# A change to a kernel

A Trainium2 kernel in Tile for eight cores. Each change is traced through the code before it is run; then its result is given, and at the end why.

## The inputs

From the reference program:

~~~python
kernel_name = 'mk_adj_preln_d4_adj_r2_0ffb12'
~~~

The reference program's inputs, by name, type and shape, before any split over the cores:

~~~text
x: bfloat16 [8, 2048, 128]
adj: bfloat16 [2048, 2048]
L0_gnn_W: bfloat16 [128, 128]
L1_gnn_W: bfloat16 [128, 128]
L1_gnn_a: bfloat16 [256, 1]
L2_gnn_Wg0: bfloat16 [128, 128]
L2_gnn_bg0: bfloat16 [128]
L2_gnn_Wg1: bfloat16 [128, 128]
L2_gnn_bg1: bfloat16 [128]
L2_gnn_Wih: bfloat16 [4, 512, 128]
L2_gnn_Whh: bfloat16 [4, 512, 128]
L2_gnn_bih: bfloat16 [4, 512]
L2_gnn_bhh: bfloat16 [4, 512]
L3_gnn_W1: bfloat16 [256, 128]
L3_gnn_b1: bfloat16 [256]
L3_gnn_g1: bfloat16 [256]
L3_gnn_be1: bfloat16 [256]
L3_gnn_W2: bfloat16 [128, 256]
L3_gnn_b2: bfloat16 [128]
L3_gnn_g2: bfloat16 [128]
L3_gnn_be2: bfloat16 [128]
~~~

## The kernel

This version passes the check below.

~~~python
import concourse.bass as bass
from concourse import masks, mybir
from concourse.libnrt import PhysicalAddress, get_dma_mask_from_physical, logical_to_physical_core_id
BF = mybir.dt.bfloat16
F32 = mybir.dt.float32
ALU = mybir.AluOpType
ACT = mybir.ActivationFunctionType
AX = mybir.AxisListType.X
GRP = [list(range(8))]
EPS = 1e-5
def input_shard_spec():
    return {"x": (("core_a", "core_b", "hbm"), None, None)}
def kernel(tc, ins, outs):
    nc = tc.nc
    V, S_, G_, PE, SY = nc.vector, nc.scalar, nc.gpsimd, nc.tensor, nc.sync
    out = outs[0]
    adj = ins["adj"]
    pid = nc.sync.partition_id()
    with (
        tc.sbuf_pool(name="const", bufs=1) as C,
        tc.sbuf_pool(name="work", bufs=1) as W,
        tc.psum_pool(name="ps", bufs=1) as PS,
    ):
        E1 = tc.sbuf_pool(name="early", bufs=1)
        X = E1.__enter__()
        class Ring:
            def __init__(self, banks):
                self.b, self.i = banks, 0
            def __call__(self, shape, dt, name="rb"):
                k = self.b[self.i % len(self.b)]
                self.i += 1
                return PS.tile(shape, dt, name=name, tag=f"b{k}")
        def bank(i, shape=(128, 512), dt=F32, name="bk"):
            return PS.tile(list(shape), dt, name=name, tag=f"b{i}")
        idn = C.tile([128, 128], BF, name="idn")
        masks.make_identity(nc, idn[:])
        ones = C.tile([128, 128], BF, name="ones")
        V.memset(ones[:], 1.0)
        zeros = C.tile([128, 512], BF, name="zeros")
        V.memset(zeros[:], 0.0)
        mhalf = C.tile([128, 16], F32, name="mhalf")
        V.memset(mhalf[:], -0.5)
        def zstart(ps_ap):
            PE.matmul(ps_ap, lhsT=zeros[:, 0:128], rhs=zeros[:, 0:ps_ap.shape[-1]], start=True, stop=False, skip_group_check=True)
        def after(a, b):
            tc.add_manual_dep(a.ins, b.ins.name, mybir.DependencyInfo(mybir.DependencyClass.NoSync, mybir.DependencyReason.DATA), reason="issue order")
        def throttle(a, b):
            tc.add_manual_dep(a.ins, b.ins.name, mybir.DependencyInfo(mybir.DependencyClass.Sync, mybir.DependencyReason.DATA), reason="few loads in flight")
        SM = X.tile([128, 16, 2048], BF, name="SM")
        AT = C.tile([128, 16, 2048], BF, name="AT")
        xin = X.tile([128, 16, 129], BF, name="xin", tag="xin")
        off = pid * 256
        asl, acol = [], []
        for t in range(2):
            a = X.tile([128, 2048], BF, name=f"asl{t}", tag="pt", bufs=2)
            SY.dma_start(out=a[:], in_=adj[bass.ds(off + t * 128, 128), :])
            asl.append(a)
        for t in range(2):
            a = X.tile([128, 8, 256], BF, name=f"acol{t}", tag="ptp", bufs=2)
            SY.dma_start(out=a[:], in_=adj[t * 1024:(t + 1) * 1024, bass.ds(off, 256)].rearrange("(t p) m -> p t m", p=128))
            acol.append(a)
        w0 = C.tile([128, 128], BF, name="w0")
        w1e = C.tile([128, 130], BF, name="w1e")
        wg0 = C.tile([128, 128], BF, name="wg0")
        wg1 = C.tile([128, 128], BF, name="wg1")
        l3w1 = W.tile([128, 2, 128], BF, name="l3w1")
        l3w2 = W.tile([128, 2, 128], BF, name="l3w2")
        rows = W.tile([64, 128], BF, name="rows")
        V.memset(rows[:], 0.0)
        bgr = C.tile([1, 2, 128], BF, name="bgr")
        bg0b = C.tile([128, 128], BF, name="bg0b")
        dgb = C.tile([128, 16, 1], BF, name="dgb")
        rowlist = [("L1_gnn_a", 2), ("L2_gnn_bg0", 1), ("L2_gnn_bg1", 1), ("L3_gnn_g1", 2), ("L3_gnn_be1", 2),
                   ("L3_gnn_g2", 1), ("L3_gnn_be2", 1), ("L2_gnn_bih", 16), ("L2_gnn_bhh", 16)]
        rpos, r = {}, 0
        small = [(w1e[:, 0:128], ins["L1_gnn_W"][:, :])]
        for nm, n in rowlist:
            src = ins[nm]
            src = src.rearrange("a b -> (a b)") if len(src.shape) == 2 else src[:]
            small.append((rows[r:r + n, :], src.rearrange("(r c) -> r c", c=128)))
            rpos[nm] = r
            r += n
        small += [
            (l3w1[:], ins["L3_gnn_W1"].rearrange("(b q) d -> q b d", q=128)),
            (l3w2[:], ins["L3_gnn_W2"].rearrange("q (b h) -> q b h", b=2)),
            (wg0[:], ins["L2_gnn_Wg0"][:, :]), (wg1[:], ins["L2_gnn_Wg1"][:, :]),
            (bg0b[:], ins["L2_gnn_bg0"][:].unsqueeze(0).to_broadcast([128, 128])),
            (bgr[:, 1, :], ins["L2_gnn_bg1"][:].unsqueeze(0)),
            (dgb[:], bass.AP(adj.tensor if hasattr(adj, "tensor") else adj, 0, [[2049, 128], [2049 * 128, 16], [1, 1]]))]
        S_.dma_start(out=xin[:, :, 0:128], in_=ins["x"][0].rearrange("(t p) f -> p t f", p=128))
        S_.dma_start(out=w0[:], in_=ins["L0_gnn_W"][:, :])
        fly = []
        for k in range(16):
            d = SY.dma_start(out=SM[:, k, :], in_=adj[k * 128:(k + 1) * 128, :])
            if 3 <= k < 9:
                throttle(d, fly[k - 3])
            fly.append(d)
            if k >= 8:
                for d, s in small[(k - 8) * 2:(k - 8) * 2 + 2]:
                    SY.dma_start(out=d, in_=s)
        for d, s in small[16:]:
            SY.dma_start(out=d, in_=s)
        tp = Ring([4, 5, 6, 7])
        dpk = W.tile([128, 2, 4], F32, name="dpk")
        for t in range(2):
            rj = W.tile([128, 2048], BF, name="rj", tag="h")
            S_.activation(rj[:], asl[t][:], ACT.Copy, accum_out=dpk[:, t, 2:3])
        pcs = bank(0, [128, 2], name="pcs")
        for t in range(2):
            for j in range(16):
                PE.matmul(pcs[:, t:t + 1], lhsT=acol[j // 8][:, j % 8, t * 128:(t + 1) * 128], rhs=ones[:, 0:1], start=(j == 0), stop=(j == 15), skip_group_check=True)
        V.tensor_copy(dpk[:, :, 3], pcs[:])
        for t in range(2):
            for hf in range(2):
                p = tp([128, 1024], BF)
                for j in range(8):
                    PE.transpose(p[:, j * 128:(j + 1) * 128], acol[hf][:, j, t * 128:(t + 1) * 128], idn[:])
                ssl = W.tile([128, 1024], BF, name="ssl", tag="zc", bufs=3)
                V.tensor_tensor(ssl[:], p[:], asl[t][:, hf * 1024:(hf + 1) * 1024], ALU.add)
                S_.activation(ssl[:], ssl[:], ACT.Relu, accum_out=dpk[:, t, hf:hf + 1])
        ds = W.tile([128, 2], F32, name="ds")
        e0 = W.tile([128, 2], F32, name="e0")
        pk = W.tile([128, 2, 3], F32, name="pk")
        V.tensor_copy(pk[:, :, 1:3], dpk[:, :, 2:4])
        V.tensor_tensor(ds[:], dpk[:, :, 0], dpk[:, :, 1], ALU.add)
        V.tensor_scalar(e0[:], ds[:], 0.0, 2.0, ALU.is_equal, ALU.mult)
        V.scalar_tensor_tensor(ds[:], ds[:], 1.0, e0[:], ALU.mult, ALU.add)
        V.tensor_scalar(ds[:], ds[:], 0.5, None, ALU.mult)
        G_.tensor_tensor(pk[:, :, 0], ds[:], mhalf[:, 0:2], ALU.pow)
        dd = W.tile([128, 16, 3], F32, name="dd")
        with tc.collective(replica_groups=GRP, shared_outs=[dd[:]], sems=1) as cc:
            (recv,) = cc.sems
            n = cc.remote_dma_broadcast_einops(dd[:].rearrange("p (r t) k -> p r (t k)", r=8), pk[:].rearrange("p t k -> p (t k)"), remote_sem=recv, repeat="R p f -> S p R f")
            got_dd = cc.wait_inc(recv, n, acquire=[dd[:]])
        q = C.tile([128, 16], F32, name="q")
        iq = C.tile([128, 16], F32, name="iq")
        nhq = C.tile([128, 16], F32, name="nhq")
        V.tensor_copy(q[:], dd[:, :, 0])
        V.reciprocal(iq[:], q[:])
        V.tensor_scalar(nhq[:], q[:], -0.5, None, ALU.mult)
        xt = C.tile([128, 16, 128], F32, name="xt")
        def ln_stats(src, ts, rs=None):
            nt = len(ts)
            st = W.tile([128, 4, 6], F32, name="st", tag="st", bufs=2)
            mv = W.tile([128, 4, 2], F32, name="mv", tag="mv", bufs=4)
            if rs is None:
                rs = W.tile([128, 4], F32, name="rs", tag="rs", bufs=4)
            for u, t in enumerate(ts):
                V.bn_stats(st[:, u, :], src[:, t, :])
                V.bn_aggr(mv[:, u, :], st[:, u, :])
            V.tensor_scalar(rs[:, 0:nt], mv[:, 0:nt, 1], EPS, None, ALU.add)
            G_.tensor_tensor(rs[:, 0:nt], rs[:, 0:nt], mhalf[:, 0:nt], ALU.pow)
            return mv, rs
        def ln_nb(mv, rs, nt):
            nb = W.tile([128, 4], F32, name="nb", tag="nb", bufs=4)
            V.tensor_scalar(nb[:, 0:nt], mv[:, 0:nt, 0], -1.0, None, ALU.mult)
            G_.tensor_tensor(nb[:, 0:nt], nb[:, 0:nt], rs[:, 0:nt], ALU.mult)
            return nb
        C4 = [list(range(c * 4, c * 4 + 4)) for c in range(4)]
        h = W.tile([128, 16, 128], BF, name="h", tag="h")
        hw = W.tile([128, 16, 129], BF, name="hw", tag="hb")
        rs0 = W.tile([128, 16], F32, name="rs0")
        xb = Ring([1, 2, 3])
        for c in range(4):
            mv, rs = ln_stats(xin[:, :, 0:128], C4[c], rs0[:, c * 4:c * 4 + 4])
            p = xb([128, 512], BF)
            for u, t in enumerate(C4[c]):
                V.tensor_scalar(h[:, t, :], xin[:, t, 0:128], mv[:, u, 0:1], 0.0, ALU.subtract, ALU.max)
                PE.transpose(p[:, u * 128:(u + 1) * 128], h[:, t, :], idn[:])
            hT = W.tile([128, 512], BF, name="hT", tag="zc", bufs=3)
            V.tensor_copy(hT[:], p[:])
            p = xb([128, 4, 128], F32)
            for u, t in enumerate(C4[c]):
                PE.matmul(p[:, u, :], lhsT=hT[:, u * 128:(u + 1) * 128], rhs=w0[:], start=True, stop=True)
            S_.activation(hw[:, c * 4:c * 4 + 4, 0:128], p[:], ACT.Copy)
        hq = W.tile([128, 16, 128], BF, name="hq", tag="h")
        hd = X.tile([128, 16, 128], BF, name="hd", tag="Gr")
        V.tensor_tensor(nhq[:], nhq[:], rs0[:], ALU.mult)
        V.tensor_tensor(iq[:], iq[:], rs0[:], ALU.mult)
        for t in range(16):
            V.tensor_scalar(hq[:, t, :], hw[:, t, 0:128], nhq[:, t:t + 1], None, ALU.mult)
        acc = [bank(i, name="acc") for i in range(4)]
        for c in range(4):
            zstart(acc[c][:])
        def r3(ap):
            return ap.rearrange("p (j c) -> p j c", c=128)
        def mask_step(k):
            kc = slice(k * 128, (k + 1) * 128)
            V.tensor_scalar(SM[:, 0:k + 1, kc], AT[:, 0:k + 1, kc], 0.0, None, ALU.not_equal)
            if k:
                V.tensor_scalar(SM[:, k, 0:k * 128], AT[:, k, 0:k * 128], 0.0, None, ALU.not_equal)
        cols = C.tile([128, 64], F32, name="cols")
        colsb = C.tile([128, 2], BF, name="colsb")
        w1T = C.tile([128, 256], BF, name="w1T")
        w2T = C.tile([128, 2, 128], BF, name="w2T")
        wT = W.tile([128, 128], BF, name="wT")
        lb = C.tile([128, 16], F32, name="lb")
        wa1 = W.tile([128, 1], F32, name="wa1")
        wa1b = C.tile([128, 128], BF, name="wa1b")
        def weight_prep():
            p = tp([128, 1024], BF)
            for j in range(2):
                PE.transpose(p[:, j * 128:(j + 1) * 128], l3w1[:, j, :], idn[:])
                PE.transpose(p[:, 256 + j * 128:256 + (j + 1) * 128], l3w2[:, j, :], idn[:])
            PE.transpose(p[:, 512:640], w1e[:, 0:128], idn[:])
            PE.transpose(p[:, 640:704], rows[:], idn[0:64, 0:64])
            V.tensor_copy(wT[:], p[:, 512:640])
            V.tensor_copy(cols[:], p[:, 640:704])
            V.tensor_copy(colsb[:], p[:, 640:642])
            V.tensor_copy(w1T[:], p[:, 0:256])
            V.tensor_copy(w2T[:], p[:, 256:512].rearrange("p (b c) -> p b c", b=2))
            a0, a1 = rpos["L2_gnn_bih"], rpos["L2_gnn_bhh"]
            V.tensor_tensor(lb[:], cols[:, a0:a0 + 16], cols[:, a1:a1 + 16], ALU.add)
            p = tp([128, 2], F32)
            PE.matmul(p[:], lhsT=wT[:], rhs=colsb[:], start=True, stop=True)
            V.tensor_copy(w1e[:, 128:129], p[:, 1:2])
            V.tensor_copy(w1e[:, 129:130], p[:, 0:1])
            V.tensor_copy(wa1[:], p[:, 0:1])
            V.tensor_scalar(wa1b[:], ones[:], wa1[:, 0:1], None, ALU.mult)
        POOLK = (2, 3, 4, 5, 6, 7, 8, 9, 10, 11, 12, 13)
        def row_part(k):
            sv = SM[:, k, 0:k * 128]
            V.tensor_scalar(sv, sv, 0.0, None, ALU.max)
            for j in range(k):
                PE.matmul(acc[j // 4][:, (j % 4) * 128:(j % 4) * 128 + 128], lhsT=SM[:, k, j * 128:(j + 1) * 128], rhs=hq[:, k, :], start=False, stop=False, skip_group_check=True)
        for k in range(16):
            kc = slice(k * 128, (k + 1) * 128)
            for hf in range(2):
                p = tp([128, 1024], BF)
                for j in range(8):
                    jj = hf * 8 + j
                    PE.transpose(p[:, j * 128:(j + 1) * 128], SM[:, k, jj * 128:(jj + 1) * 128], idn[:])
                S_.activation(AT[:, hf * 8:hf * 8 + 8, kc], r3(p[:]), ACT.Copy)
                n = min(8, k + 1 - hf * 8)
                if n > 0:
                    sv = SM[:, hf * 8:hf * 8 + n, kc]
                    V.tensor_tensor(sv, r3(p[:, 0:n * 128]), sv, ALU.add)
                    V.tensor_scalar(sv, sv, 0.0, None, ALU.max)
            ak = acc[k // 4][:, (k % 4) * 128:(k % 4) * 128 + 128]
            if k:
                sv = SM[:, k, 0:k * 128]
                ti = (G_ if k in POOLK else V).tensor_tensor(sv, sv, AT[:, k, 0:k * 128], ALU.add)
                if k == POOLK[0]:
                    after(ti, got_dd)
            if k > 1:
                row_part(k - 1)
            for j in range(k + 1):
                PE.matmul(ak, lhsT=SM[:, j, kc], rhs=hq[:, j, :], start=False, stop=False, skip_group_check=True)
            if k == 15:
                row_part(15)
            if k >= 5:
                mask_step(k - 5)
            if 6 <= k < 10:
                c = k - 6
                for t in C4[c]:
                    S_.activation(hd[:, t, :], hw[:, t, 0:128], ACT.Copy, scale=iq[:, t:t + 1])
                PE.matmul(acc[c][:], lhsT=idn[:], rhs=hd[:, c * 4:c * 4 + 4, :], start=False, stop=False, skip_group_check=True)
            if k == 11:
                weight_prep()
        x2 = C.tile([128, 16, 128], F32, name="x2")
        h = W.tile([128, 16, 128], BF, name="h", tag="h")
        Gr = X.tile([128, 2048], BF, name="Gr", tag="Gr")
        JORD = [0, 1, 2, 3, 4, 5, 6, 7, 8, 9, 10, 11, 12, 13, 14, 15]
        ATILES = (1, 5, 9)
        PTILES = (2, 6, 10, 14)
        whf = X.tile([128, len(ATILES), 129], BF, name="whf")
        s12 = W.tile([128, 16, 2], F32, name="s12")
        E2 = W.tile([128, 16], F32, name="E2")
        T2 = W.tile([128, 16], F32, name="T2")
        NT2 = W.tile([128, 16], F32, name="NT2")
        F2 = W.tile([128, 16], F32, name="F2")
        tpb = Ring([4, 5, 6, 7])
        lnv = {}
        def stage_a(c):
            r0 = W.tile([128, 4, 128], BF, name="r0", tag="r0", bufs=2)
            for u in range(4):
                t = c * 4 + u
                S_.activation(r0[:, u, :], acc[c][:, u * 128:(u + 1) * 128], ACT.Relu, scale=q[:, t:t + 1])
            (V if c == 0 else G_).tensor_tensor(xt[:, c * 4:c * 4 + 4, :], xin[:, c * 4:c * 4 + 4, 0:128], r0[:], ALU.add)
            mv, rs = ln_stats(xt, C4[c])
            lnv[c] = (mv, rs, ln_nb(mv, rs, 4))
        def stage_b(c):
            mv, rs, nb = lnv[c]
            p = tpb([128, 512], BF)
            for u, t in enumerate(C4[c]):
                if u % 2:
                    V.tensor_scalar(h[:, t, :], xt[:, t, :], mv[:, u, 0:1], rs[:, u:u + 1], ALU.subtract, ALU.mult)
                else:
                    S_.activation(h[:, t, :], xt[:, t, :], ACT.Relu, scale=rs[:, u:u + 1], bias=nb[:, u:u + 1])
                PE.transpose(p[:, u * 128:(u + 1) * 128], h[:, t, :], idn[:])
            hT = W.tile([128, 512], BF, name="hT", tag="zc", bufs=3)
            V.tensor_scalar(hT[:], p[:], 0.0, None, ALU.max)
            p = tpb([128, 512], F32)
            PE.matmul(p[:], lhsT=wa1b[:], rhs=hT[:], start=True, stop=True)
            S_.activation(Gr[:, c * 512:(c + 1) * 512], p[:], ACT.Exp, scale=0.8)
            pw = []
            for v in range(2):
                p = tpb([128, 2, 256], F32)
                pw.append(p)
                cv = slice(c * 4 + v * 2, c * 4 + v * 2 + 2)
                for u in range(2):
                    w = v * 2 + u
                    PE.matmul(p[:, u, 0:130], lhsT=hT[:, w * 128:(w + 1) * 128], rhs=w1e[:], start=True, stop=True)
                S_.activation(E2[:, cv], p[:, :, 128], ACT.Exp)
                S_.activation(T2[:, cv], p[:, :, 128], ACT.Exp, scale=-0.8)
                S_.activation(F2[:, cv], p[:, :, 128], ACT.Exp, scale=0.2)
            c4 = slice(c * 4, c * 4 + 4)
            V.tensor_copy(whx[:, c4, 128], E2[:, c4])
            for v in range(2):
                t0 = c * 4 + v * 2
                V.tensor_tensor(whx[:, t0:t0 + 2, 0:128], pw[v][:, :, 0:128], E2[:, t0:t0 + 2].unsqueeze(2).to_broadcast([128, 2, 128]), ALU.mult)
                for u in range(2):
                    t = t0 + u
                    if t in ATILES:
                        i = ATILES.index(t)
                        S_.activation(whf[:, i, 0:128], pw[v][:, u, 0:128], ACT.Copy, scale=F2[:, t:t + 1])
                        V.tensor_copy(whf[:, i, 128:129], F2[:, t:t + 1])
                V.tensor_copy(s12[:, t0:t0 + 2, :], pw[v][:, :, 128:130])
            V.tensor_scalar(NT2[:, c4], T2[:, c4], -1.0, None, ALU.mult)
        stage_a(0)
        mask_step(11)
        stage_a(1)
        whx = W.tile([128, 16, 129], BF, name="whx", tag="hb")
        stage_b(0)
        stage_a(2)
        mask_step(12)
        stage_b(1)
        stage_a(3)
        mask_step(13)
        stage_b(2)
        mask_step(14)
        stage_b(3)
        mask_step(15)
        att = [bank(i, [128, 387], name="att") for i in range(6)]
        aview = [att[t // 3][:, (t % 3) * 129:(t % 3) * 129 + 129] for t in range(16)]
        for b in range(6):
            zstart(att[b][:])
        pts = {}
        def prep(j):
            kind = "a" if j in ATILES else "p" if j in PTILES else "d"
            pt = X.tile([128, 2048], BF, name="pt" + kind, tag={"a": "pta", "p": "ptp", "d": "pt"}[kind], bufs=2)
            if kind == "a":
                S_.activation(pt[:], Gr[:], ACT.Relu, bias=NT2[:, j:j + 1])
            else:
                V.tensor_scalar(pt[:], Gr[:], T2[:, j:j + 1], None, ALU.max)
            if kind == "p":
                G_.tensor_tensor(pt[:], pt[:], SM[:, j, :], ALU.mult)
            pts[j] = pt
        def finish_(j):
            pt = pts.pop(j)
            if j in ATILES:
                for t in range(16):
                    PE.matmul(aview[t], lhsT=SM[:, j, t * 128:(t + 1) * 128], rhs=whf[:, ATILES.index(j), :], start=False, stop=False, skip_group_check=True)
            if j not in PTILES:
                V.tensor_tensor(pt[:], pt[:], SM[:, j, :], ALU.mult)
            for t in range(16):
                PE.matmul(aview[t], lhsT=pt[:, t * 128:(t + 1) * 128], rhs=whx[:, j, :], start=False, stop=False, skip_group_check=True)
        order = [j for j in range(16)]
        early = [j for j in order if j in PTILES or j in ATILES]
        dts = [j for j in order if j not in early]
        prep(PTILES[0])
        prep(ATILES[0])
        done_p = done_a = 1
        for j in order:
            if j in dts:
                prep(j)
            if j in ATILES and done_a < len(ATILES):
                prep(ATILES[done_a])
                done_a += 1
            if j == PTILES[done_p - 1] - 1 and done_p < len(PTILES):
                prep(PTILES[done_p])
                done_p += 1
            finish_(j)
        dinv = C.tile([128, 16], F32, name="dinv")
        V.tensor_tensor(dinv[:], dd[:, :, 1], dd[:, :, 2], ALU.add)
        V.scalar_tensor_tensor(dinv[:], dinv[:], 1.0, dgb[:, :, 0], ALU.add, ALU.subtract)
        G_.tensor_tensor(dinv[:], dinv[:], mhalf[:], ALU.pow)
        rd = W.tile([128, 16], F32, name="rd")
        for b in range(6):
            n = min(3, 16 - b * 3)
            V.reciprocal(rd[:, b * 3:b * 3 + n], att[b][:].rearrange("p (t k) -> p t k", k=129)[:, 0:n, 128])
            for u in range(n):
                t = b * 3 + u
                if u == 2:
                    S_.activation(x2[:, t, :], aview[t][:, 0:128], ACT.Copy, scale=rd[:, t:t + 1])
                    G_.tensor_tensor(x2[:, t, :], x2[:, t, :], xt[:, t, :], ALU.add)
                else:
                    V.scalar_tensor_tensor(x2[:, t, :], aview[t][:, 0:128], rd[:, t:t + 1], xt[:, t, :], ALU.mult, ALU.add)
        E1.__exit__(None, None, None)
        E2_ = tc.sbuf_pool(name="late", bufs=1, reuse_waits="tile")
        L = E2_.__enter__()
        AB = [6, 7, 0, 1]
        rg = Ring([2, 3, 4, 5])
        rsb = W.tile([128, 16], BF, name="rsb")
        dinvb = W.tile([128, 16], BF, name="dinvb")
        rsB = L.tile([128, 2048], BF, name="rsB")
        dinvB = L.tile([128, 2048], BF, name="dinvB")
        V.tensor_copy(rsb[:], dd[:, :, 1])
        V.tensor_copy(dinvb[:], dinv[:])
        h = W.tile([128, 16, 128], BF, name="h", tag="h")
        for c in range(4):
            mv, rs = ln_stats(x2, C4[c])
            nb = ln_nb(mv, rs, 4)
            for u, t in enumerate(C4[c]):
                if u % 2:
                    V.tensor_scalar(h[:, t, :], x2[:, t, :], mv[:, u, 0:1], rs[:, u:u + 1], ALU.subtract, ALU.mult)
                    V.tensor_scalar(h[:, t, :], h[:, t, :], 0.0, None, ALU.max)
                else:
                    S_.activation(h[:, t, :], x2[:, t, :], ACT.Relu, scale=rs[:, u:u + 1], bias=nb[:, u:u + 1])
        wihT = L.tile([128, 2048], BF, name="wihT")
        whhT = L.tile([128, 2048], BF, name="whhT")
        wraw = []
        for nm in ("L2_gnn_Wih", "L2_gnn_Whh"):
            src = L.tile([128, 16, 128], BF, name="wraw", tag="wraw", bufs=2)
            SY.dma_start(out=src[:], in_=ins[nm].rearrange("p (g q) h -> q (p g) h", q=128))
            wraw.append(src)
        def lstm_w(i, hf):
            p = rg([128, 1024], BF)
            for j in range(8):
                PE.transpose(p[:, j * 128:(j + 1) * 128], wraw[i][:, hf * 8 + j, :], idn[:])
            S_.activation((wihT, whhT)[i][:, hf * 1024:(hf + 1) * 1024], p[:], ACT.Copy)
        def row_bc(dst, src, c, ring=rg):
            p = ring([128, 512], F32)
            for u in range(4):
                t = c * 4 + u
                PE.matmul(p[:, u * 128:(u + 1) * 128], lhsT=src[:, t:t + 1].to_broadcast([128, 128]), rhs=idn[:], start=True, stop=True)
            S_.activation(dst[:, c * 512:(c + 1) * 512], p[:], ACT.Copy)
        acc = [bank(i, name="acc") for i in AB]
        for m in range(16):
            for c in range(4):
                PE.matmul(acc[c][:], lhsT=h[:, m, :], rhs=AT[:, m, c * 512:(c + 1) * 512], start=(m == 0), stop=(m == 15))
            if 4 <= m < 8:
                row_bc(rsB, rsb, m - 4)
            if 8 <= m < 12:
                lstm_w((m - 8) // 2, m % 2)
        h1 = W.tile([128, 16, 128], BF, name="h1", tag="hb")
        for c in range(4):
            ag = W.tile([128, 512], BF, name="ag", tag="zc" if c % 2 else "r0", bufs=2 + c % 2)
            (S_.activation(ag[:], acc[c][:], ACT.Copy) if c % 2 == 0 else V.tensor_copy(ag[:], acc[c][:]))
            p = rg([128, 4, 128], F32)
            c4 = slice(c * 4, c * 4 + 4)
            for u in range(4):
                t = c * 4 + u
                PE.matmul(p[:, u, :], lhsT=ag[:, u * 128:(u + 1) * 128], rhs=wg0[:], start=True, stop=(c % 2 == 0))
                if c % 2:
                    PE.matmul(p[:, u, :], lhsT=rsB[0:1, t * 128:(t + 1) * 128], rhs=bg0b[0:1, :], start=False, stop=True)
                else:
                    V.scalar_tensor_tensor(h1[:, t, :], bg0b[:], dd[:, t, 1:2], p[:, u, :], ALU.mult, ALU.add)
            if c % 2:
                S_.activation(h1[:, c4, :], p[:], ACT.Relu)
            else:
                V.tensor_scalar(h1[:, c4, :], h1[:, c4, :], 0.0, None, ALU.max)
        hl = L.tile([128, 2048], BF, name="hl")
        LB = [2, 4, 1, 5]
        def l2b(c):
            cs = slice(c * 512, (c + 1) * 512)
            a = bank(LB[c], name="acc")
            for m in range(16):
                PE.matmul(a[:], lhsT=h1[:, m, :], rhs=AT[:, m, cs], start=(m == 0), stop=(m == 15))
            ag = W.tile([128, 512], BF, name="ag", tag="zc", bufs=3)
            V.tensor_copy(ag[:], a[:])
            p = bank(LB[c], name="pm")
            PE.matmul(p[:], lhsT=wg1[:], rhs=ag[:], start=True, stop=False)
            PE.matmul(p[:], lhsT=bgr[:, 1, :], rhs=rsB[0:1, cs], start=False, stop=True)
            V.tensor_scalar(hl[:, cs], p[:], 0.0, None, ALU.max)
        rings = [Ring([6, 7, 0]), Ring([2, 3]), Ring([4, 5])]
        def lstm(pp, lo, hi, half):
            nw = (hi - lo) // pp
            hv = hl[:, lo:lo + nw * pp].rearrange("p (w s) -> p w s", s=pp)
            cst = hprev = None
            for s in range(pp):
                yield s
                g = {}
                for gi in ((0, 2, 3) if s == 0 else (0, 2, 1, 3)):
                    p = rings[half]([128, 512], F32, name="lp")
                    wsl = slice((pp - 1) * 512 + gi * 128, (pp - 1) * 512 + gi * 128 + 128)
                    PE.matmul(p[:, 0:nw], lhsT=wihT[:, wsl], rhs=hv[:, :, s], start=True, stop=(s == 0))
                    if s:
                        PE.matmul(p[:, 0:nw], lhsT=whhT[:, wsl], rhs=hprev[:, 0:nw], start=False, stop=True)
                    gt = L.tile([128, 512], BF, name=f"g{gi}", tag=f"g{gi}{half}", bufs=2)
                    S_.activation(gt[:, 0:nw], p[:, 0:nw], ACT.Tanh if gi == 2 else ACT.Sigmoid,
                                  bias=lb[:, (pp - 1) * 4 + gi:(pp - 1) * 4 + gi + 1])
                    g[gi] = gt
                cn = L.tile([128, 512], BF, name="cn", tag=f"cn{half}", bufs=3)
                V.tensor_tensor(cn[:, 0:nw], g[0][:, 0:nw], g[2][:, 0:nw], ALU.mult)
                if s:
                    V.tensor_tensor(cst[:, 0:nw], cst[:, 0:nw], g[1][:, 0:nw], ALU.mult)
                    V.tensor_tensor(cn[:, 0:nw], cn[:, 0:nw], cst[:, 0:nw], ALU.add)
                cst = cn
                th = L.tile([128, 512], BF, name="th", tag=f"th{half}", bufs=2)
                S_.activation(th[:, 0:nw], cn[:, 0:nw], ACT.Tanh)
                if s == pp - 1:
                    V.tensor_tensor(hv[:, :, s], th[:, 0:nw], g[3][:, 0:nw], ALU.mult)
                else:
                    hprev = L.tile([128, 512], BF, name="hp", tag=f"hp{half}", bufs=2)
                    V.tensor_tensor(hprev[:, 0:nw], th[:, 0:nw], g[3][:, 0:nw], ALU.mult)
        def chain(parts, half):
            for a in parts:
                yield from lstm(*a, half)
        def weave(plan):
            items = []
            for gen, start, end, n in plan:
                items += [(start + (end - start) * i / n, len(items) + i, gen) for i in range(n + 1)]
            for _, _, gen in sorted(items, key=lambda x: x[:2]):
                next(gen, None)
        def jobs(fns):
            for f in fns:
                yield f()
        h3 = W.tile([128, 16, 128], BF, name="h", tag="h")
        a3 = {}
        groups = [[0, 1, 2], [3, 4, 5], [6, 7, 8], [9, 10, 11], [12, 13], [14, 15]]
        xr = Ring([1])
        xe = Ring([1, 3])
        def x3_group(gi):
            ts = groups[gi]
            nt = len(ts)
            p = (xr if gi < 4 else xe)([128, 512], BF)
            for u, t in enumerate(ts):
                PE.transpose(p[:, u * 128:(u + 1) * 128], hl[:, t * 128:(t + 1) * 128], idn[:])
            tsl = slice(ts[0], ts[-1] + 1)
            V.tensor_tensor(x2[:, tsl, :], x2[:, tsl, :], p[:, 0:nt * 128].rearrange("p (u f) -> p u f", f=128), ALU.add)
            mv, rs = ln_stats(x2, ts)
            G_.tensor_tensor(rs[:, 0:nt], rs[:, 0:nt], dinv[:, tsl], ALU.mult)
            nb = ln_nb(mv, rs, nt) if gi >= 4 else None
            for u, t in enumerate(ts):
                if gi < 4 or u == 1:
                    V.tensor_scalar(h3[:, t, :], x2[:, t, :], mv[:, u, 0:1], rs[:, u:u + 1], ALU.subtract, ALU.mult)
                    V.tensor_scalar(h3[:, t, :], h3[:, t, :], 0.0, None, ALU.max)
                else:
                    S_.activation(h3[:, t, :], x2[:, t, :], ACT.Relu, scale=rs[:, u:u + 1], bias=nb[:, u:u + 1])
            if gi == 0:
                for c in range(3):
                    a3[c] = bank(AB[c], name="acc")
            if gi < 4:
                for m in ts:
                    for c in range(3):
                        PE.matmul(a3[c][:], lhsT=h3[:, m, :], rhs=AT[:, m, c * 512:(c + 1) * 512], start=(m == 0), stop=False, skip_group_check=True)
        weave([
            (jobs([lambda c=c: l2b(c) for c in range(4)]), -4, 18, 4),
            (chain([(1, 0, 512), (1, 512, 768), (2, 0, 768), (3, 0, 768), (4, 0, 768)], 0), -1, 42, 11),
            (chain([(1, 768, 1024), (1, 1024, 1536), (2, 768, 1536), (3, 768, 1536), (4, 768, 1536)], 1), 8, 52, 11),
            (chain([(1, 1536, 2048), (2, 1536, 2048), (3, 1536, 2046), (4, 1536, 2048)], 2), 18.1, 60, 10),
            (jobs([lambda c=c: row_bc(dinvB, dinvb, c, xr) for c in range(4)]), 30, 42, 4),
            (jobs([lambda g=g: x3_group(g) for g in range(2)]), 42.1, 44, 2),
            (jobs([lambda g=g: x3_group(g) for g in range(2, 4)]), 52.1, 54, 2),
        ])
        a3[3] = bank(2, name="acc")
        for m in range(12):
            PE.matmul(a3[3][:], lhsT=h3[:, m, :], rhs=AT[:, m, 1536:2048], start=(m == 0), stop=False, skip_group_check=True)
        for g in range(4, 6):
            x3_group(g)
        acc, h = a3, h3
        z = L.tile([128, 2, 2048], BF, name="z")
        st1 = W.tile([128, 2, 4, 6], F32, name="st1")
        for c in range(4):
            cs = slice(c * 512, (c + 1) * 512)
            for m in range(12, 16):
                PE.matmul(acc[c][:], lhsT=h[:, m, :], rhs=AT[:, m, cs], start=False, stop=False, skip_group_check=True)
            for u in range(4):
                PE.matmul(acc[c][:, u * 128:(u + 1) * 128], lhsT=h[:, c * 4 + u, :], rhs=idn[:], start=False, stop=True, skip_group_check=True)
            ag = W.tile([128, 512], BF, name="ag", tag="zc", bufs=3)
            V.tensor_tensor(ag[:], acc[c][:], dinvB[:, cs], ALU.mult)
            for b in range(2):
                p = rg([128, 512], F32)
                PE.matmul(p[:], lhsT=w1T[:, b * 128:(b + 1) * 128], rhs=ag[:], start=True, stop=True)
                V.bn_stats(st1[:, b, c, :], p[:])
                S_.activation(z[:, b, cs], p[:], ACT.Copy)
        x3b = W.tile([128, 16, 128], BF, name="x3b", tag="hb")
        x3T = L.tile([128, 2048], BF, name="x3T")
        for c in range(4):
            G_.tensor_copy(x3b[:, c * 4:c * 4 + 4, :], x2[:, c * 4:c * 4 + 4, :])
            p = rg([128, 512], BF)
            for u in range(4):
                PE.transpose(p[:, u * 128:(u + 1) * 128], x3b[:, c * 4 + u, :], idn[:])
            S_.activation(x3T[:, c * 512:(c + 1) * 512], p[:], ACT.Copy)
        def bn_scale(st, nb_, gname, bname, uid):
            ev = W.tile([128, 8, nb_ * 24], F32, name=f"ev{uid}")
            with tc.collective(replica_groups=GRP, shared_outs=[ev[:]], sems=1) as cc:
                (recv,) = cc.sems
                n = cc.remote_dma_broadcast_einops(ev[:], st[:].rearrange("p b c k -> p (b c k)"), remote_sem=recv, repeat="R p f -> S p R f")
                cc.wait_inc(recv, n, acquire=[ev[:]])
            m2 = W.tile([128, nb_, 2], F32, name=f"m2{uid}")
            e2 = W.tile([128, nb_, 192], F32, name=f"e2{uid}")
            sc = W.tile([128, nb_], F32, name=f"sc{uid}")
            bi = W.tile([128, nb_], F32, name=f"bi{uid}")
            for b in range(nb_):
                V.tensor_copy(e2[:, b, :].rearrange("p (r k) -> p r k", r=8), ev[:, :, b * 24:(b + 1) * 24])
                V.bn_aggr(m2[:, b, :], e2[:, b, :])
            V.tensor_scalar(sc[:], m2[:, :, 1], EPS, None, ALU.add)
            G_.tensor_tensor(sc[:], sc[:], mhalf[:, 0:nb_], ALU.pow)
            g0, b0 = rpos[gname], rpos[bname]
            V.tensor_tensor(sc[:], sc[:], cols[:, g0:g0 + nb_], ALU.mult)
            V.tensor_tensor(bi[:], m2[:, :, 0], sc[:], ALU.mult)
            V.tensor_tensor(bi[:], cols[:, b0:b0 + nb_], bi[:], ALU.subtract)
            return sc, bi
        sc1, bi1 = bn_scale(st1, 2, "L3_gnn_g1", "L3_gnn_be1", "a")
        hz = L.tile([128, 2, 2048], BF, name="hz")
        st2 = W.tile([128, 1, 4, 6], F32, name="st2")
        for c in range(4):
            cs = slice(c * 512, (c + 1) * 512)
            o2 = bank((6, 7, 0, 1)[c], name="o2")
            for b in range(2):
                if b == 0:
                    S_.activation(hz[:, b, cs], z[:, b, cs], ACT.Relu, scale=sc1[:, b:b + 1], bias=bi1[:, b:b + 1])
                else:
                    V.tensor_scalar(hz[:, b, cs], z[:, b, cs], sc1[:, b:b + 1], bi1[:, b:b + 1], ALU.mult, ALU.add)
                    V.tensor_scalar(hz[:, b, cs], hz[:, b, cs], 0.0, None, ALU.max)
                PE.matmul(o2[:], lhsT=w2T[:, b, :], rhs=hz[:, b, cs], start=(b == 0), stop=(b == 1))
            V.bn_stats(st2[:, 0, c, :], o2[:])
        ob = L.tile([128, 16, 128], BF, name="ob")
        x3v = x3T[:].rearrange("f (p t) -> f t p", t=16)
        hzv = hz[:].rearrange("f b (p t) -> f b t p", t=16)
        fin = [rg([128, 4, 128], F32, name="fin") for c in range(4)]
        for c in range(4):
            zstart(fin[c][:].rearrange("p u f -> p (u f)"))
            for u in range(4):
                PE.matmul(fin[c][:, u, :], lhsT=x3v[:, c * 4 + u, :], rhs=idn[:], start=False, stop=False, skip_group_check=True)
        sc2, bi2 = bn_scale(st2, 1, "L3_gnn_g2", "L3_gnn_be2", "b")
        dsc = W.tile([128, 128], BF, name="dsc")
        dbi = W.tile([128, 128], BF, name="dbi")
        w2s = W.tile([128, 2, 128], BF, name="w2s")
        V.tensor_scalar(dsc[:], idn[:], sc2[:, 0:1], None, ALU.mult)
        p = bank(6, [128, 128], name="scb")
        PE.matmul(p[:], lhsT=ones[:], rhs=dsc[:], start=True, stop=True)
        V.tensor_scalar(dbi[:], idn[:], bi2[:, 0:1], None, ALU.mult)
        for b in range(2):
            V.tensor_tensor(w2s[:, b, :], w2T[:, b, :], p[:], ALU.mult)
        for c in range(4):
            for u in range(4):
                PE.matmul(fin[c][:, u, :], lhsT=ones[:], rhs=dbi[:], start=False, stop=False, skip_group_check=True)
        for c in range(4):
            for u in range(4):
                for b in range(2):
                    PE.matmul(fin[c][:, u, :], lhsT=hzv[:, b, c * 4 + u, :], rhs=w2s[:, b, :], start=False, stop=True, skip_group_check=True)
            if c % 2:
                S_.activation(ob[:, c * 4:c * 4 + 4, :], fin[c][:], ACT.Copy)
            else:
                V.tensor_copy(ob[:, c * 4:c * 4 + 4, :], fin[c][:])
        obf = ob[:].rearrange("p t f -> p (t f)")
        halves = [AT[:, 0:4, :].rearrange("p a (b c) -> p (a b) c", c=1024), AT[:, 4:8, :].rearrange("p a (b c) -> p (a b) c", c=1024)]
        def route(src, node, rank):
            home = src - src % 8
            a = logical_to_physical_core_id(home + rank, node, trn_type="TRN2")
            b = logical_to_physical_core_id(home, node, trn_type="TRN2")
            return PhysicalAddress.from_phys(b), get_dma_mask_from_physical(a, b)
        with tc.collective(replica_groups=GRP, shared_outs=[halves[0], halves[1]], sems=2) as cc:
            for arm in tc.SwitchCoreId([mybir.EngineType.Pool]):
                rank = arm.logical % 8
                if rank:
                    to, mask = route(arm.logical, arm.node_id_4, rank)
                    for hf in range(2):
                        cc.remote_dma(halves[hf][:, rank, :], obf[:, hf * 1024:(hf + 1) * 1024], remote_sem=cc.sems[hf],
                                      pid=to.pnc, routing_id=to.rid, dma_engine_mask=mask)
                else:
                    cc.wait_entry_barrier(synchronizes=[halves[0], halves[1]])
                    n = sum(bin(route(arm.logical, arm.node_id_4, r)[1]).count("1") for r in range(1, 8))
                    for hf in range(2):
                        cc.wait_inc(cc.sems[hf], n, acquire=[halves[hf]])
        for hf in range(2):
            for b in range(8):
                src = halves[hf][:, b, :] if b else obf[:, hf * 1024:(hf + 1) * 1024]
                (SY if b % 2 else S_).dma_start(out=out[b].rearrange("(p t) f -> p (t f)", p=128)[:, hf * 1024:(hf + 1) * 1024], in_=src)
        E2_.__exit__(None, None, None)
~~~

## The check

Each version is built for the chip and then run in the instruction-level simulator with its race detector on. The run must end, and the outputs must be finite and agree with the reference within bounds. A version can fail by a data race, a semaphore race, a deadlock, NaN or inf, wrong values, a read of memory that it has not written, or a refusal by the build. The simulator fills memory that was never written with NaN and refuses most reads of bytes that still belong to an earlier tile. Tile gives a tile its slot at its first write; tiles of one tag take their slots in the order in which the code first writes them, while other ready work may be reordered; a deadlock over slots is found when the kernel is built.

## Change 1, to the kernel above

~~~diff
--- before.py
+++ after.py
@@ -433,6 +433,8 @@
                 row_bc(rsB, rsb, m - 4)
             if 8 <= m < 12:
                 lstm_w((m - 8) // 2, m % 2)
+            if m >= 12:
+                row_bc(dinvB, dinvb, m - 12)
         h1 = W.tile([128, 16, 128], BF, name="h1", tag="hb")
         for c in range(4):
             ag = W.tile([128, 512], BF, name="ag", tag="zc" if c % 2 else "r0", bufs=2 + c % 2)
@@ -452,66 +454,79 @@
                 V.tensor_scalar(h1[:, c4, :], h1[:, c4, :], 0.0, None, ALU.max)
         hl = L.tile([128, 2048], BF, name="hl")
         LB = [2, 4, 1, 5]
-        def l2b(c):
+        lacc, lag = {}, {}
+        def l2b_mm(c, m0, m1):
+            if m0 == 0:
+                lacc[c] = bank(LB[c], name="acc")
+            for m in range(m0, m1):
+                PE.matmul(lacc[c][:], lhsT=h1[:, m, :], rhs=AT[:, m, c * 512:(c + 1) * 512], start=(m == 0), stop=(m == 15))
+            if m1 == 16:
+                lag[c] = W.tile([128, 512], BF, name="ag", tag="zc", bufs=3)
+                V.tensor_copy(lag[c][:], lacc[c][:])
+        def l2b_fin(c):
             cs = slice(c * 512, (c + 1) * 512)
-            a = bank(LB[c], name="acc")
-            for m in range(16):
-                PE.matmul(a[:], lhsT=h1[:, m, :], rhs=AT[:, m, cs], start=(m == 0), stop=(m == 15))
-            ag = W.tile([128, 512], BF, name="ag", tag="zc", bufs=3)
-            V.tensor_copy(ag[:], a[:])
             p = bank(LB[c], name="pm")
-            PE.matmul(p[:], lhsT=wg1[:], rhs=ag[:], start=True, stop=False)
+            PE.matmul(p[:], lhsT=wg1[:], rhs=lag[c][:], start=True, stop=False)
             PE.matmul(p[:], lhsT=bgr[:, 1, :], rhs=rsB[0:1, cs], start=False, stop=True)
             V.tensor_scalar(hl[:, cs], p[:], 0.0, None, ALU.max)
-        rings = [Ring([6, 7, 0]), Ring([2, 3]), Ring([4, 5])]
-        def lstm(pp, lo, hi, half):
-            nw = (hi - lo) // pp
-            hv = hl[:, lo:lo + nw * pp].rearrange("p (w s) -> p w s", s=pp)
-            cst = hprev = None
-            for s in range(pp):
-                yield s
-                g = {}
-                for gi in ((0, 2, 3) if s == 0 else (0, 2, 1, 3)):
-                    p = rings[half]([128, 512], F32, name="lp")
+        rings = [Ring([6, 7, 0]), Ring([1, 2, 3]), Ring([4, 5])]
+        def chain(parts, ci):
+            for pp, lo, hi in parts:
+                nw = (hi - lo) // pp
+                hv = hl[:, lo:lo + nw * pp].rearrange("p (w s) -> p w s", s=pp)
+                cst = hprev = None
+                pre = {}
+                def xmm(gi, s):
+                    p = rings[ci]([128, 512], F32, name="lp")
                     wsl = slice((pp - 1) * 512 + gi * 128, (pp - 1) * 512 + gi * 128 + 128)
                     PE.matmul(p[:, 0:nw], lhsT=wihT[:, wsl], rhs=hv[:, :, s], start=True, stop=(s == 0))
+                    pre[gi] = (p, wsl)
+                for s in range(pp):
+                    g = {}
+                    for gi in ((0, 2, 3) if s == 0 else (0, 2, 1, 3)):
+                        if gi not in pre:
+                            xmm(gi, s)
+                        p, wsl = pre.pop(gi)
+                        if s:
+                            PE.matmul(p[:, 0:nw], lhsT=whhT[:, wsl], rhs=hprev[:, 0:nw], start=False, stop=True)
+                        gt = L.tile([128, 512], BF, name=f"g{gi}", tag=f"g{gi}{ci}", bufs=2)
+                        S_.activation(gt[:, 0:nw], p[:, 0:nw], ACT.Tanh if gi == 2 else ACT.Sigmoid,
+                                      bias=lb[:, (pp - 1) * 4 + gi:(pp - 1) * 4 + gi + 1])
+                        g[gi] = gt
+                    cn = L.tile([128, 512], BF, name="cn", tag=f"cn{ci}", bufs=3)
+                    V.tensor_tensor(cn[:, 0:nw], g[0][:, 0:nw], g[2][:, 0:nw], ALU.mult)
                     if s:
-                        PE.matmul(p[:, 0:nw], lhsT=whhT[:, wsl], rhs=hprev[:, 0:nw], start=False, stop=True)
-                    gt = L.tile([128, 512], BF, name=f"g{gi}", tag=f"g{gi}{half}", bufs=2)
-                    S_.activation(gt[:, 0:nw], p[:, 0:nw], ACT.Tanh if gi == 2 else ACT.Sigmoid,
-                                  bias=lb[:, (pp - 1) * 4 + gi:(pp - 1) * 4 + gi + 1])
-                    g[gi] = gt
-                cn = L.tile([128, 512], BF, name="cn", tag=f"cn{half}", bufs=3)
-                V.tensor_tensor(cn[:, 0:nw], g[0][:, 0:nw], g[2][:, 0:nw], ALU.mult)
-                if s:
-                    V.tensor_tensor(cst[:, 0:nw], cst[:, 0:nw], g[1][:, 0:nw], ALU.mult)
-                    V.tensor_tensor(cn[:, 0:nw], cn[:, 0:nw], cst[:, 0:nw], ALU.add)
-                cst = cn
-                th = L.tile([128, 512], BF, name="th", tag=f"th{half}", bufs=2)
-                S_.activation(th[:, 0:nw], cn[:, 0:nw], ACT.Tanh)
-                if s == pp - 1:
-                    V.tensor_tensor(hv[:, :, s], th[:, 0:nw], g[3][:, 0:nw], ALU.mult)
-                else:
-                    hprev = L.tile([128, 512], BF, name="hp", tag=f"hp{half}", bufs=2)
-                    V.tensor_tensor(hprev[:, 0:nw], th[:, 0:nw], g[3][:, 0:nw], ALU.mult)
-        def chain(parts, half):
-            for a in parts:
-                yield from lstm(*a, half)
-        def weave(plan):
-            items = []
-            for gen, start, end, n in plan:
-                items += [(start + (end - start) * i / n, len(items) + i, gen) for i in range(n + 1)]
-            for _, _, gen in sorted(items, key=lambda x: x[:2]):
-                next(gen, None)
-        def jobs(fns):
-            for f in fns:
-                yield f()
+                        V.tensor_tensor(cst[:, 0:nw], cst[:, 0:nw], g[1][:, 0:nw], ALU.mult)
+                        V.tensor_tensor(cn[:, 0:nw], cn[:, 0:nw], cst[:, 0:nw], ALU.add)
+                    cst = cn
+                    yield
+                    th = L.tile([128, 512], BF, name="th", tag=f"th{ci}", bufs=2)
+                    S_.activation(th[:, 0:nw], cn[:, 0:nw], ACT.Tanh)
+                    if s == pp - 1:
+                        V.tensor_tensor(hv[:, :, s], th[:, 0:nw], g[3][:, 0:nw], ALU.mult)
+                    else:
+                        hprev = L.tile([128, 512], BF, name="hp", tag=f"hp{ci}", bufs=2)
+                        V.tensor_tensor(hprev[:, 0:nw], th[:, 0:nw], g[3][:, 0:nw], ALU.mult)
+                        for gi in (0, 2, 1, 3)[:len(rings[ci].b)]:
+                            xmm(gi, s + 1)
+                    yield
+        chains = [
+            chain([(1, 0, 512), (1, 512, 768), (2, 0, 768), (3, 0, 768), (4, 0, 768)], 0),
+            chain([(1, 768, 1024), (1, 1024, 1536), (2, 768, 1536), (3, 768, 1536), (4, 768, 1536)], 1),
+            chain([(1, 1536, 2048), (2, 1536, 2048), (3, 1536, 2046), (4, 1536, 2048)], 2),
+        ]
+        phases = [22, 22, 20]
+        def go(*cs):
+            for c in cs:
+                if phases[c]:
+                    phases[c] -= 1
+                    next(chains[c])
         h3 = W.tile([128, 16, 128], BF, name="h", tag="h")
-        a3 = {}
+        a3, lnx = {}, {}
         groups = [[0, 1, 2], [3, 4, 5], [6, 7, 8], [9, 10, 11], [12, 13], [14, 15]]
         xr = Ring([1])
         xe = Ring([1, 3])
-        def x3_group(gi):
+        def x3a(gi):
             ts = groups[gi]
             nt = len(ts)
             p = (xr if gi < 4 else xe)([128, 512], BF)
@@ -521,34 +536,84 @@
             V.tensor_tensor(x2[:, tsl, :], x2[:, tsl, :], p[:, 0:nt * 128].rearrange("p (u f) -> p u f", f=128), ALU.add)
             mv, rs = ln_stats(x2, ts)
             G_.tensor_tensor(rs[:, 0:nt], rs[:, 0:nt], dinv[:, tsl], ALU.mult)
-            nb = ln_nb(mv, rs, nt) if gi >= 4 else None
-            for u, t in enumerate(ts):
+            lnx[gi] = (mv, rs, ln_nb(mv, rs, nt) if gi >= 4 else None)
+        def x3h(gi):
+            mv, rs, nb = lnx[gi]
+            for u, t in enumerate(groups[gi]):
                 if gi < 4 or u == 1:
                     V.tensor_scalar(h3[:, t, :], x2[:, t, :], mv[:, u, 0:1], rs[:, u:u + 1], ALU.subtract, ALU.mult)
-                    V.tensor_scalar(h3[:, t, :], h3[:, t, :], 0.0, None, ALU.max)
                 else:
                     S_.activation(h3[:, t, :], x2[:, t, :], ACT.Relu, scale=rs[:, u:u + 1], bias=nb[:, u:u + 1])
-            if gi == 0:
-                for c in range(3):
-                    a3[c] = bank(AB[c], name="acc")
-            if gi < 4:
-                for m in ts:
-                    for c in range(3):
-                        PE.matmul(a3[c][:], lhsT=h3[:, m, :], rhs=AT[:, m, c * 512:(c + 1) * 512], start=(m == 0), stop=False, skip_group_check=True)
-        weave([
-            (jobs([lambda c=c: l2b(c) for c in range(4)]), -4, 18, 4),
-            (chain([(1, 0, 512), (1, 512, 768), (2, 0, 768), (3, 0, 768), (4, 0, 768)], 0), -1, 42, 11),
-            (chain([(1, 768, 1024), (1, 1024, 1536), (2, 768, 1536), (3, 768, 1536), (4, 768, 1536)], 1), 8, 52, 11),
-            (chain([(1, 1536, 2048), (2, 1536, 2048), (3, 1536, 2046), (4, 1536, 2048)], 2), 18.1, 60, 10),
-            (jobs([lambda c=c: row_bc(dinvB, dinvb, c, xr) for c in range(4)]), 30, 42, 4),
-            (jobs([lambda g=g: x3_group(g) for g in range(2)]), 42.1, 44, 2),
-            (jobs([lambda g=g: x3_group(g) for g in range(2, 4)]), 52.1, 54, 2),
-        ])
-        a3[3] = bank(2, name="acc")
-        for m in range(12):
-            PE.matmul(a3[3][:], lhsT=h3[:, m, :], rhs=AT[:, m, 1536:2048], start=(m == 0), stop=False, skip_group_check=True)
-        for g in range(4, 6):
-            x3_group(g)
+            for u, t in enumerate(groups[gi]):
+                if gi < 4 or u == 1:
+                    V.tensor_scalar(h3[:, t, :], h3[:, t, :], 0.0, None, ALU.max)
+        def x3mm(ms, cl):
+            for c in cl:
+                if c not in a3:
+                    a3[c] = bank((6, 7, 0, 2)[c], name="acc")
+            for m in ms:
+                for c in cl:
+                    PE.matmul(a3[c][:], lhsT=h3[:, m, :], rhs=AT[:, m, c * 512:(c + 1) * 512], start=(m == 0), stop=False, skip_group_check=True)
+        ET = mybir.EngineType
+        with tc.manual_schedule(engines={ET.PE, ET.Activation, ET.DVE}):
+            l2b_mm(0, 0, 16)
+            l2b_mm(1, 0, 4)
+            l2b_fin(0)
+            l2b_mm(1, 4, 12)
+            go(0)
+            l2b_mm(1, 12, 16)
+            l2b_mm(2, 0, 4)
+            go(0)
+            l2b_fin(1)
+            l2b_mm(2, 4, 12)
+            go(0, 1)
+            l2b_mm(2, 12, 16)
+            l2b_mm(3, 0, 4)
+            go(0, 0, 1)
+            l2b_fin(2)
+            l2b_mm(3, 4, 10)
+            go(1, 0)
+            l2b_mm(3, 10, 16)
+            go(0, 1, 1)
+            go(0)
+            l2b_fin(3)
+            go(1, 0, 2)
+            while phases[0]:
+                go(1, 2, 0)
+            rings[1] = Ring([2, 3])
+            go(1)
+            x3a(0)
+            go(2)
+            x3a(1)
+            go(1, 2)
+            x3h(0)
+            go(1, 2)
+            x3h(1)
+            go(1)
+            x3mm(groups[0], range(3))
+            go(2, 1)
+            x3mm(groups[1], range(3))
+            while phases[1]:
+                go(2, 1)
+            go(2)
+            x3a(2)
+            go(2)
+            x3a(3)
+            go(2)
+            x3h(2)
+            go(2)
+            x3h(3)
+            go(2)
+            x3mm(groups[2], range(3))
+            go(2)
+            x3mm(groups[3], range(3))
+            while phases[2]:
+                go(2)
+            x3a(4)
+            x3a(5)
+            x3mm(range(12), [3])
+            x3h(4)
+            x3h(5)
         acc, h = a3, h3
         z = L.tile([128, 2, 2048], BF, name="z")
         st1 = W.tile([128, 2, 4, 6], F32, name="st1")
~~~

### Trace

1. The hunks in order.
 - Aggregation loop: for `m >= 12` it adds `row_bc(dinvB, dinvb, m - 12)`, which takes four `rg` tiles (b2 to b5).
 - `l2b` is split into `l2b_mm(c, m0, m1)` (tile `lacc[c]` in bank `LB[c]`, copy into `lag[c]`, tag zc) and `l2b_fin(c)` (tile `pm` in the same bank, output `hl`).
 - `rings[1]` goes from `Ring([2, 3])` to `Ring([1, 2, 3])`. `lstm`, `weave` and `jobs` go; `chain` now yields twice per step and prefetches input matmuls through `xmm` and `pre`.
 - `phases = [22, 22, 20]` and `go` step the chains.
 - `x3_group` is split into `x3a`, `x3h` and `x3mm`; `a3` takes banks 6, 7, 0, 2.
 - The weave becomes one sequence under `tc.manual_schedule(engines={ET.PE, ET.Activation, ET.DVE})`.

2. Added `row_bc`. Is `dinvb` written by then? `V.tensor_copy(dinvb[:], dinv[:])` stands before the loop. `rg` has four banks, and after 4 (`rsB`), 4 (`lstm_w`) and now 4 more calls its index is a multiple of four, so the `h1` tiles still take b2, b3, b4, b5. `dinvB` is fully written for c = 0..3 before its reader in the final aggregation. This hunk changes nothing else.

3. Generator counts. Chain 0 has parts with pp = 1, 1, 2, 3, 4, so 11 steps and 22 yields. Chain 1 is the same. Chain 2 has 1 + 2 + 3 + 4 = 10 steps and 20 yields. `go` skips when `phases[c]` is 0, so no `StopIteration` arises, and the last `hv` write precedes the last yield. The counts agree with `phases`.

4. Prefetch against ring size. With three banks, `xmm` is issued for gates 0, 2, 1 of step s + 1. At that step the activations of 0, 2, 1 are written in code first, then gate 3 takes the bank of gate 0, whose reader is already earlier in the code. With two banks, gates 0 and 2 are prefetched and gate 1 takes gate 0's bank after its activation. Inside one ring, no tile waits on a later instruction.

5. The rings also share banks with `l2b`. `LB = [2, 4, 1, 5]` puts `lacc[2]` on b1, and `Ring([1, 2, 3])` makes b1 the first bank of chain 1. Can chain 1 ask for b1 while `lacc[2]` is open? The scheduled sequence, by hand:
 - `l2b_mm(0, 0, 16)`: b2, then the copy to `lag[0]`.
 - `l2b_mm(1, 0, 4)`: b4 opened.
 - `l2b_fin(0)`: `pm` in b2; `hl[:, 0:512]`.
 - `l2b_mm(1, 4, 12)`.
 - `go(0)`: chain 0, part (1, 0, 512), gates on b6, b7, b0. Their previous tiles, `acc[0..2]`, were read by the `ag` copies.
 - `l2b_mm(1, 12, 16)`, copy to `lag[1]`.
 - `l2b_mm(2, 0, 4)`: `lacc[2] = bank(1)`; the m = 0 matmul is its first write and takes b1.
 - `go(0)`: tanh and `hl[:, 0:512]`.
 - `l2b_fin(1)`: b4; `hl[:, 512:1024]`.
 - `l2b_mm(2, 4, 12)`: `lacc[2]` now has m = 0..11.
 - `go(0, 1)`: chain 0 takes b6, b7, b0 for (1, 512, 768). Chain 1 starts (1, 768, 1024) with `pre` empty, so `xmm(0, 0)` runs `rings[ci]([128, 512], F32, name="lp")` with `i = 0`, so k = 1 and tag b1.
 - `l2b_mm(2, 12, 16)`: matmuls m = 12..15 into `lacc[2]`, and only then `V.tensor_copy(lag[c][:], lacc[c][:])`.
 So the new tile of tag b1 is asked for between m = 11 and m = 12 of the old one.

6. What follows? `PS` is opened with `bufs=1` and each bank is its own tag, so b1 has one slot. The tile `lp` gets it at its first write, the matmul `PE.matmul(p[:, 0:nw], lhsT=wihT[:, wsl], rhs=hv[:, :, s], start=True, ...)`. The slot becomes free when all accesses of `lacc[2]` are done, including PE matmuls m = 12..15 and the DVE copy to `lag[2]`. Those matmuls stand after the `lp` matmul in the code.

7. Could the scheduler move m = 12..15 ahead, since `h1` and `AT` are ready? Outside a fixed order it could, as other ready work may be reordered. Here the block names `ET.PE` in `manual_schedule`, which fixes PE to code order; its definition is not in the printed code, and this reading rests on its name and on the hand-interleaved sequence inside it. On PE, then, `lp` stands ahead of `l2b_mm(2, 12, 16)` and waits for a release that needs it. The Trainium skill (TensorE) also states that MATMULs start and complete in program order; only LDWEIGHTS is pulled ahead, so the hardware offers no way round. The cycle is PE on itself: `lp` in b1 needs `lacc[2]` released, which needs m = 12, which is queued behind `lp`.

8. Would an earlier release of `lacc[2]` break the cycle? There is no copy of `lacc[2]` before `m1 == 16`, so none is possible. Nothing dynamic decides it; every build meets the same order.

9. The other shared banks. `l2b_mm(3, ...)` uses b5 and chain 2 (`Ring([4, 5])`) first runs in `go(1, 0, 2)` after `l2b_fin(3)`, so b4 and b5 are closed by then. Bank 2 after `l2b_fin(0)` is free for chain 1. Only b1 overlaps.

10. Ring swap. Chain 1 makes 6 phases before the `while phases[0]` loop; chain 0 has 9 done, so the loop runs 13 trips and chain 1 stands at 19. Phase 15 begins the pp = 4 part, so 19 is the first half of s = 2 and `pre` is empty when `rings[1] = Ring([2, 3])` runs. The next `go(1)` prefetches gates 0 and 2 into b2 and b3, whose tiles were read. `x3a(0)` then takes b1 with no open tile. This place is sound.

11. Tail. `a3` on b6, b7, b0 opens at `x3mm(groups[0], range(3))` after chain 0 has ended; b2 opens after chain 1 has ended; `x3a(4)` and `x3a(5)` take b1 and b3. `x3h` reads `lnx[gi]` set by its own `x3a`. No further fault shows here.

12. Weighing: one fault, met on every schedule under the fixed PE order, namely chain 1's first gate tile claiming b1 while `lacc[2]` still has four matmuls and its copy to come. The slot wait closes on itself, and the build should find it before any simulation. The remaining doubt is whether `manual_schedule` really holds PE to code order. The forecast is a deadlock over slots.

Verdict before the run: it deadlocks (chance of passing: 6 in 100).

### Result

The version deadlocked.

~~~text
concourse.bass_interp.DeadlockException: Deadlock detected!
Tile lp_2196 (needed by I-2197, InstMatmult from kernel.py::482) is waiting for a slot of tag 'b1' of pool 'ps' (bufs=1); all of that tag's slots are held by acc_2162.
If the tiles on a line above must be live at the same time, raise bufs= for their tag or give some of them another tag.
Core 0, ins I-2199, InstActivation from kernel.py::493 deadlocked waiting for instruction I-2197, InstMatmult from kernel.py::482 to complete in instruction I-2199
Core 0, ins I-2201, InstMatmult from kernel.py::482 deadlocked waiting for instruction I-2197, InstMatmult from kernel.py::482 to start in instruction I-2201
Core 0, ins I-2203, InstActivation from kernel.py::493 deadlocked waiting for instruction I-2201, InstMatmult from kernel.py::482 to complete in instruction I-2203
Core 0, ins I-2203, InstActivation from kernel.py::493 deadlocked waiting for instruction I-2199, InstActivation from kernel.py::493 to start in instruction I-2203
Core 0, ins I-2205, InstMatmult from kernel.py::482 deadlocked waiting for instruction I-2201, InstMatmult from kernel.py::482 to start in instruction I-2205
Core 0, ins I-2207, InstActivation from kernel.py::493 deadlocked waiting for instruction I-2203, InstActivation from kernel.py::493 to start in instruction I-2207
Core 0, ins I-2209, InstTensorTensor from kernel.py::497 deadlocked waiting for instruction I-2199, InstActivation from kernel.py::493 to complete in instruction I-2209
Core 0, ins I-2209, InstTensorTensor from kernel.py::497 deadlocked waiting for instruction I-2203, InstActivation from kernel.py::493 to complete in instruction I-2209
Core 0, ins I-2210, InstMatmult from kernel.py::462 deadlocked waiting for i
~~~

## Trying a fix

Steps 5 to 8 found this: I-2197 is chain 1's first `xmm` matmul, `lp_2196` its tile on b1, and `acc_2162` the `lacc[2]` opened there by `LB`. A repair must keep `lacc[2]` off b1; b5, then b4 for `lacc[3]`, are free.

~~~diff
--- before.py
+++ after.py
@@ -454,5 +454,5 @@
                 V.tensor_scalar(h1[:, c4, :], h1[:, c4, :], 0.0, None, ALU.max)
         hl = L.tile([128, 2048], BF, name="hl")
-        LB = [2, 4, 1, 5]
+        LB = [2, 4, 5, 4]
         lacc, lag = {}, {}
         def l2b_mm(c, m0, m1):
~~~

Chain 1 then finds b1 released by the aggregation. The second b4 accumulator opens at `l2b_mm(3, 0, 4)`, after `l2b_fin(1)` has issued its last reader; b5 holds only the third one and its `pm`. Chain 2 starts on b4 and b5 after `l2b_fin(3)`. The phase counts and the swap to `Ring([2, 3])` hold on a recount. The remaining risk is a fault behind the deadlock, in values or in the tail's banks; a pass is likely. Chance of passing: 88 in 100.

The patched version passed the check.

The run confirms that the deadlock is gone and shows no second fault; the patched version was not run on a chip. The patch cures the fault and keeps the weave. It gives up the separate bank of `lacc[3]`, which now waits for the reader of `l2b_fin(1)`'s `pm` on b4. "A repair must keep `lacc[2]` off b1" is too strong: leaving `rings[1]` at `Ring([2, 3])` until `l2b_fin(2)` is another place to mend.

## Why change 1 failed

A tag with `bufs=1` has one slot, and a new tile gets it only after every access of the old one. The slot count comes from the code and the message. When any of those accesses stands behind the new tile's first write on an engine held to code order, the wait closes on itself. Here these are the matmuls m = 12..15 into `lacc[2]`, behind the first `lp` matmul on PE.

Before the change `l2b` ran all 16 matmuls and the copy in one call, and chain 1 used `Ring([2, 3])`, so no chain could meet an open accumulator in its bank.

On a chip. The build stops while the instructions are being ordered, so no program exists and nothing reaches a chip.

The trace in hindsight. The forecast was right. Step 5 decided it, and step 6 added the one slot and the late copy.

The recount agrees: 22, 22 and 20 yields; chain 0 at 9 and chain 1 at 6 before the 13-trip loop; chain 1 at 19 after it.

Step 7 rested on a guess from the name `manual_schedule`, whose definition is not printed. The result bears it out for PE here: the later matmuls did not move ahead of the waiting one. Steps 9 to 11 found no second fault, and the patched version, which keeps those lines apart from `LB`, passed.

To carry over. When a matmul accumulation is split into pieces with other work woven between them in a fixed engine order, list the bank of each open accumulator at every gap and check that no ring used in that gap asks for the same single-slot tag.
